# A change to a kernel

A Trainium2 kernel in raw Bass. Each change is traced through the code before it is run; then its result is given, and at the end why.

## The inputs

The reference program's inputs, by name, type and shape:

~~~text
x: float32 [1250, 512]
src: int32 [40000]
dst: int32 [40000]
edge_attr_128: float32 [40000, 128]
edge_weight: float32 [40000]
L0_gnn_wc: float32 [512, 512]
L0_gnn_wn: float32 [512, 512]
L0_gnn_bias: float32 [512]
L1_gnn_Wq: float32 [2, 512, 512]
L1_gnn_bq: float32 [2, 512]
L1_gnn_Wk: float32 [2, 512, 512]
L1_gnn_Wv: float32 [2, 512, 512]
L1_gnn_Wo: float32 [2, 512, 512]
L1_gnn_bo: float32 [2, 512]
L1_gnn_W1: float32 [2, 256, 512]
L1_gnn_b1: float32 [2, 256]
L1_gnn_W2: float32 [2, 512, 256]
L1_gnn_b2: float32 [2, 512]
L1_gnn_g1: float32 [2, 512]
L1_gnn_beta1: float32 [2, 512]
L1_gnn_g2: float32 [2, 512]
L1_gnn_beta2: float32 [2, 512]
L1_gnn_ln_g: float32 [512]
L1_gnn_ln_b: float32 [512]
L2_gnn_W: float32 [512, 512]
L2_gnn_b: float32 [512]
L3_gnn_W_edge: float32 [128, 512]
L3_gnn_b_edge: float32 [512]
L3_gnn_eps: float32 []
L3_gnn_W1: float32 [512, 1024]
L3_gnn_b1: float32 [1024]
L3_gnn_g1: float32 [1024]
L3_gnn_be1: float32 [1024]
L3_gnn_W2: float32 [1024, 512]
L3_gnn_b2: float32 [512]
L3_gnn_g2: float32 [512]
L3_gnn_be2: float32 [512]
L3_gnn_gA: float32 [512]
L3_gnn_bA: float32 [512]
L3_gnn_M1: float32 [512, 1024]
L3_gnn_M2: float32 [1024, 512]
L3_gnn_gB: float32 [512]
L3_gnn_bB: float32 [512]
~~~

## The kernel

This version passes the check below. Parts that the changes do not touch are left out, as marked.

~~~python
import collections
import concourse.bass as bass
from concourse import mybir
F32 = mybir.dt.float32
F32R = mybir.dt.float32r
F16 = mybir.dt.float16
BF16 = mybir.dt.bfloat16
I32 = mybir.dt.int32
U32 = mybir.dt.uint32
U16 = mybir.dt.uint16
ALU = mybir.AluOpType
ACT = mybir.ActivationFunctionType
AX = mybir.AxisListType.X
P = 128
N = 1250
D = 512
E = 40000
NB = -(-N // P)
NP = NB * P
KC = D // P
# ... lines 21 to 35 left out
H = 8
DH = D // H
HP = H // 2
# ... lines 39 to 56 left out
class Region:
    times = collections.Counter()
    def __init__(self, nc, start, end):
        self.nc, self.at, self.end = nc, start, end
    def take(self, name, shape, dt):
        size = {F32: 4, F32R: 4, I32: 4, U32: 4, F16: 2, BF16: 2, U16: 2}[dt]
        for n in shape[1:]:
            size *= n
        Region.times[name] += 1
        again = f"_{Region.times[name]}" if Region.times[name] > 1 else ""
        t = self.nc.alloc_sbuf_tensor_at(name + again, shape, dt, offset=self.at)
        self.at += -(-size // 32) * 32
        assert self.at <= self.end, (name, self.at, self.end)
        return t
# ... lines 71 to 81 left out
    def variance(self, dve, me, ready, first=0, end=None):
        dve.wait_ge(me.sem, me.n)
        dve.tensor_scalar(self.var[:, first:end], self.mean_var[:, first:end, 1], EPS, None, ALU.add).then_inc(ready, 1)
    def invert(self, dve, me, first=0, end=None):
# ... lines 86 to 99 left out
def constants(pool, k, made):
    pool.memset(k.ident[:], 0.0).then_inc(made, 1)
    pool.memset(k.before[:], 1.0).then_inc(made, 1)
    pool.memset(k.ones[:], 1.0).then_inc(made, 1)
    pool.wait_ge(made, 3)
    pool.affine_select(out=k.ident[:], in_=k.ident[:], compare_op=ALU.not_equal, fill=1.0,
                       base=0, pattern=[[-1, P]], channel_multiplier=1).then_inc(made, 1)
    pool.affine_select(out=k.before[:], in_=k.before[:], compare_op=ALU.is_gt, fill=0.0,
                       base=0, pattern=[[1, P]], channel_multiplier=-1).then_inc(made, 1)
    pool.iota(k.node_row[:], pattern=[[1, NP]], base=0, channel_multiplier=0,
              allow_small_or_imprecise_dtypes=True).then_inc(made, 1)
    pool.iota(k.row128[:], pattern=[[1, P]], base=1, channel_multiplier=0,
              allow_small_or_imprecise_dtypes=True).then_inc(made, 1)
    pool.iota(k.row128f[:], pattern=[[1, P]], base=1, channel_multiplier=0,
              allow_small_or_imprecise_dtypes=True).then_inc(made, 1)
    pool.iota(k.groups_row[:], pattern=[[1, NPAIR + 2]], base=0, channel_multiplier=0,
              allow_small_or_imprecise_dtypes=True).then_inc(made, 1)
    pool.iota(k.pad_rows[:], pattern=[[0, 1]], base=0, channel_multiplier=1,
              allow_small_or_imprecise_dtypes=True).then_inc(made, 1)
    pool.iota(k.part_of[:], pattern=[[0, 1]], base=0, channel_multiplier=1,
              allow_small_or_imprecise_dtypes=True).then_inc(made, 1)
    pool.wait_ge(made, 11)
    pool.tensor_scalar(k.pad_rows[:], k.pad_rows[:], float(last_rows(NB - 1)), 1.0, ALU.is_ge, ALU.mult).then_inc(made, 1)
    pool.iota(k.row_of_each[:], pattern=[[1, P], [0, GT]], base=1, channel_multiplier=0,
              allow_small_or_imprecise_dtypes=True).then_inc(made, 1)
# ... lines 125 to 144 left out
def scatter_edges(pool, first, edge_pos, rec, slots_dram, slots, scattered, tile_placed):
    for n, c in enumerate(range(first, EC)):
# ... lines 147 to 154 left out
def sort_edges(nc, k, a):
    S = nc.alloc_semaphore
    made, cleared, loaded, prefilled = S("const_made"), S("edges_cleared"), S("edges_loaded"), S("slots_prefilled")
# ... lines 158 to 186 left out
    rings.end = is_in_at
# ... lines 188 to 212 left out
    with nc.Block() as block:
        T, THROUGH, AHEAD, M, PAIRS, FROM = range(6)
# ... lines 215 to 240 left out
        def _(pool):
            constants(pool, k, made)
# ... lines 243 to 259 left out
        def _(dve):
# ... lines 261 to 275 left out
            dve.wait_ge(made, PART_MADE)
# ... lines 277 to 295 left out
            def offsets():
                dve.wait_ge(offsets_ready, 2)
                me.then(dve.tensor_tensor_scan(row(THROUGH), k.ones[:, 0:NK3], ps_tot[:, 0:NK3], 0.0, ALU.mult, ALU.add))
                me.then(dve.tensor_tensor(row(AHEAD), row(THROUGH), ps_tot[:, 0:NK3], ALU.subtract))
                me.then(dve.scalar_tensor_tensor(in_block[:], by_block(THROUGH)[:, :, 2], float(GE - 1), by_block(AHEAD)[:, :, 0], ALU.add, ALU.subtract))
# ... lines 301 to 305 left out
                me.then(dve.scalar_tensor_tensor(base_b[:], first_group, float(GE), by_block(AHEAD)[:, :, 0], ALU.mult, ALU.subtract))
                me.then(dve.tensor_tensor(by_block(M), by_block(AHEAD), of_block(base_b[:]), ALU.add))
                me.then(dve.scalar_tensor_tensor(row(M), row(M), -1.0, ps_off[:, 0:NK3], ALU.add, ALU.add))
            scanned, terms = [], 0
            for b in range(NK3):
                if b == NK3 * 3 // 4:
                    dve.wait_ge(prefilled, 16)
                scanned.append(me.mark(dve.tensor_tensor_scan(prefix[:, b, :], one_row[:], is_in[:, b, :], 0.0, ALU.mult, ALU.add)))
# ... lines 314 to 342 left out
            dve.wait_ge(made, ROWS_MADE)
# ... lines 344 to 348 left out
            start = by_block(AHEAD)[:, :, 0]
            me.mark(dve.tensor_tensor(span_f[:, 0, :].rearrange("p (b t) -> p b t", t=3), by_block(AHEAD), of_block(start), ALU.subtract))
# ... lines 351 to 383 left out
            def turn_of(j, first):
                return ps_rows[:, j, first:first + NPAIR].rearrange("p (i u) -> p i u", u=2)[:, :, 0]
            def pair_words():
                dve.wait_ge(pair_rows_made, 1)
                me.mark(dve.tensor_copy(k.tile0[:], ps_rows[:, 0, 0:NPAIR]))
                me.then(dve.tensor_copy(key_row[:], turn_of(1, 0)))
                me.mark(dve.tensor_copy(k.words[:, 0:NPAIR // 2, 0], turn_of(3, 1)))
                me.mark(dve.scalar_tensor_tensor(k.words[:, 0:NPAIR // 2, 1], key_row[:], 512.0, turn_of(2, 2), ALU.mult, ALU.add))
# ... lines 392 to 412 left out
            for q, part in enumerate(MOVED):
# ... lines 414 to 428 left out
        def _(pe):
# ... lines 430 to 441 left out
            def sum_terms(first, end):
                for b in range(first, end):
                    pe.wait_ge(terms_made, b + 1)
                    m = pe.matmul(ps_pos, k.ident[:], prefix[:, b, :], start=(b == 0), stop=(b == NK3 - 1))
                return m
            pe.wait_ge(made, TRIANGLE_MADE)
            pe.wait_ge(x_loaded, 32)
            for b in range(NB):
# ... lines 450 to 455 left out
                for c in range(KC):
                    t = pe.transpose(ps_d[:, b % DENSE, c * P:(c + 1) * P], k.alpha[:, b, c * P:(c + 1) * P], k.ident[:])
# ... lines 458 to 465 left out
            for c in range(PE_COLS):
# ... lines 467 to 476 left out
                if n == 2 * NB:
                    pe.wait_ge(alpha_summed, NB - 2)
                    pe.wait_ge(pair_values_made, 1)
                    for j in range(4):
                        m = pe.matmul(ps_rows[:, j, :], of_pair[:, j:j + 1], k.ident[:], start=True, stop=True)
# ... lines 482 to 486 left out
        def _(act):
            act.wait_ge(loaded, 48)
            act.copy(k.rec[:, :, 0], src_i[:]).then_inc(rec_copied, 1)
            act.copy(k.rec[:, :, 2], ew_s[:]).then_inc(rec_copied, 1)
            act.copy(ew_high[:], ew_s[:]).then_inc(w_high_made, 1)
            for b in range(NB):
                act.wait_ge(x_transposed, b + 1)
                act.copy(xt[:, :, b * P:(b + 1) * P], ps_d[:, b % DENSE, :].rearrange("p (c n) -> p c n", c=KC)).then_inc(xt_copied, 1)
            def copy_beta(n):
                act.wait_ge(dense_done, n + 1)
                act.copy(k.beta[:, n, :], ps_d[:, dense_bank(n), :])
                act.copy(k.beta_whole[:, n, :], ps_d[:, dense_bank(n), :]).then_inc(beta_copied, 1)
# ... lines 499 to 516 left out
            act.copy(pe_w[:], ps_p[:, 3, :]).then_inc(high_copied, 1)
            for i in range(CLEARED - BY_DVE_LAST - BY_POOL):
                act.activation(acc_c[:, i, :], k.node_row[:, 0:512], ACT.Copy, scale=0.0)
            for q, (part, to) in enumerate(zip(MOVED, (k.src_idx, k.slot_dst, k.id_idx))):
                act.wait_ge(merged, q + 1)
                act.copy(to[:], slots[:, :, part])
ROUND = 1.5 * 2.0 ** 23
def take_ids_apart(nc, k, pool, parts):
    me = Steps(nc, pool, "numbers_pool")
    number, above, below = (parts[:, q, :] for q in range(3))
    def divide(x, by):
        me.then(pool.tensor_scalar(above, x, 1.0 / by, -(by - 1) / 2 / by, ALU.mult, ALU.add))
        me.then(pool.tensor_scalar(above, above, ROUND, None, ALU.add))
        me.then(pool.tensor_scalar(above, above, -ROUND, None, ALU.add))
        me.then(pool.tensor_scalar(below, above, -float(by), None, ALU.mult))
        me.then(pool.tensor_tensor(x, x, below, ALU.add))
# ... lines 533 to 536 left out
    divide(number, 512)
    add_to_number(EC)
    divide(k.slot_dst[:], 256)
    add_to_number(8 * EC)
    me.then(pool.tensor_copy(k.id_idx[:], number))
def edge_matrices(nc, k, features):
    S = nc.alloc_semaphore
# ... lines 544 to 551 left out
    features.places(nc, beside)
    acc_c, acc_a = (m[:].rearrange("p b n -> p (b n)") for m in (k.acc_c, k.acc_a))
    words = k.words[:].rearrange("p i h -> p (i h)").bitcast(I32)
    with nc.Block() as block:
        @block.gpsimd
        def _(pool):
            take_ids_apart(nc, k, pool, parts)
            features.gather(pool, 0, GATHERED[0])
        @block.vector
        def _(dve):
# ... lines 562 to 579 left out
            def add(g, u, block_of, third, following=None):
                to = dve.snap(block_of * NP + third * C3)
                dve.wait_ge(added, g * 2 + 4)
                for c, acc in enumerate((acc_c, acc_a)):
                    dve.wait_ge(chunk_done, g * 2 + c + 5)
                    rows = acc[:, bass.ds(to, C3)]
                    dve.tensor_tensor(rows, k.bank[:, 2 * u + c, 0:C3], rows, ALU.add).then_inc(added, 1)
# ... lines 587 to 636 left out
                        m.then_inc(chunk_done, 1)
class Features:
    def __init__(self, nc, k, a):
        S = nc.alloc_semaphore
        self.k, self.a = k, a
        self.passed = S("features_passed")
        self.got, self.saved = [S(f"features_got{u}") for u in range(FRING)], [S(f"features_saved{u}") for u in range(FRING)]
# ... lines 644 to 649 stand in the diff
                gate(pool, self.saved[u], 16 * times, self.passed)
            for t in range(g * GT, (g + 1) * GT):
                pool.indirect_dma_start(out=self.rows[:, u, t % GT * ED:(t % GT + 1) * ED], out_offset=None, in_=self.a.edge_attr_128,
# ... lines 653 to 662 stand in the diff
    gamma_done, y_done, sources_summed, sources_counted = S("gamma_done"), S("y0_done"), S("sources_summed"), S("sources_counted")
    var_ready, dev_ready, x1_ready, x1_stored = S("var0_ready"), S("dev0_ready"), S("x1_ready"), S("x1_stored")
    x1t_done, x1t_copied = S("x1t_transposed"), S("x1t_copied")
    minus_made, absent = S("minus_one_made"), S("absent_masked")
    beta_split, high_made, low_made = S("beta_split"), S("count_high_made"), S("count_low_made")
    counts_above, logs_made, logs_masked = S("counts_above"), S("logs_made"), S("logs_masked")
    GAMMAS, COUNTED = 6, 2
    ROWS = 3
    TURNED = Q_RING
# ... lines 672 to 674 left out
    r = Region(nc, k.acc_end - 4 * NB * NP, k.tail - 4 * KC * NP)
# ... lines 676 to 684 left out
    after_weights = Region(nc, following.wq_at + 4 * KC * D + 8 * KC * D, k.tail - 4 * KC * NP)
    inv = after_weights.take("inv0", [P, NB], F32)
    norm = Norm(nc, after_weights, "norm0", NB)
    over_x1t = Region(nc, k.tail - 4 * KC * NP, k.tail)
# ... lines 689 to 693 left out
    with nc.Block() as block:
        @block.gpsimd
        def _(pool):
# ... lines 697 to 704 left out
            for s in range(NB):
                pool.wait_ge(high_made, s + 1)
                if s >= 2:
                    pool.wait_ge(gamma_done, s - 1)
                pool.tensor_tensor(count_low[:, s % 2], k.acc_c[:, :, s * P:(s + 1) * P], high_of(s).bitcast(F32), ALU.subtract).then_inc(low_made, 1)
        @block.tensor
        def _(pe):
            for s in range(NB):
                if s >= 2:
                    pe.wait_ge(at_copied, s - 1)
                for b in range(NB):
                    t = pe.transpose(k.bank[:, 4 * (s % 2) + b // 4, b % 4 * P:(b % 4 + 1) * P], k.acc_a[:, b, s * P:(s + 1) * P], k.ident[:])
                t.then_inc(at_turned, 1)
            for s in range(NB):
# ... lines 719 to 725 left out
                pe.wait_ge(high_made, s + 1)
# ... lines 727 to 732 left out
                pe.wait_ge(low_made, s + 1)
# ... lines 734 to 742 left out
            for b in range(NB):
# ... lines 744 to 746 left out
                for c in range(KC):
                    t = pe.transpose(k.bank[:, TURNED[b % len(TURNED)], c * P:(c + 1) * P], y[:, b, c * P:(c + 1) * P], k.ident[:])
# ... lines 749 to 756 left out
        def _(act):
            def high(s):
                act.copy(high_of(s), k.acc_c[:, :, s * P:(s + 1) * P]).then_inc(high_made, 1)
            high(0)
            act.wait_ge(minus_made, 2)
            for s in range(NB):
# ... lines 763 to 765 left out
                act.copy(at_rows[:, s % ROWS, 0:2 * 512].rearrange("p (b n) -> p b n", n=512), k.bank[:, 4 * (s % 2):4 * (s % 2) + 2, :])
                act.copy(at_rows[:, s % ROWS, 2 * 512:NP], k.bank[:, 4 * (s % 2) + 2, 0:NP - 2 * 512]).then_inc(at_copied, 1)
# ... lines 768 to 770 left out
            for s in range(NB):
# ... lines 772 to 780 left out
                if s + 3 < NB:
                    act.wait_ge(gamma_done, s + 2)
                    act.wait_ge(low_made, s + 2)
# ... lines 784 to 787 left out
            for b in range(NB):
# ... lines 789 to 792 left out
                columns, turned_rows = slice(b * P, (b + 1) * P), k.bank[:, TURNED[b % len(TURNED)], :].rearrange("p (c n) -> p c n", c=KC)
                act.copy(following.x_high[:, :, columns], turned_rows).then_inc(following.x_high_made, 1)
                act.copy(k.x1t[:, :, columns], turned_rows).then_inc(x1t_copied, 1)
# ... lines 796 to 798 left out
        def _(dve):
# ... lines 800 to 816 left out
            me.mark(dve.tensor_copy(inv[:, 0:NB - 1], k.bank[:, 7, 0:NB - 1]))
            me.then(dve.tensor_tensor(inv[:, NB - 1:NB], k.bank[:, 7, NB - 1:NB], k.pad_rows[:], ALU.add))
            me.then(dve.reciprocal(inv[:], inv[:]))
            for s in range(NB):
                log_counts(s)
                dve.wait_ge(gamma_done, s + 1)
                dve.scalar_tensor_tensor(y[:, s, :], k.bank[:, s % GAMMAS, :], inv[:, s:s + 1], y[:, s, :], ALU.mult, ALU.add).then_inc(y_done, 1)
# ... lines 824 to 830 left out
            for b in range(NB):
# ... lines 832 to 834 left out
                columns = slice(b * P, (b + 1) * P)
                dve.wait_ge(following.x_high_made, b + 1)
                dve.wait_ge(x1t_copied, b + 1)
                dve.tensor_tensor(following.x_low[:, :, columns], k.x1t[:, :, columns], following.x_high[:, :, columns].bitcast(F32),
# ... lines 839 to 858 left out
def exact(pe, to, left, right, chunks, arrive=None):
    for n, c in enumerate(chunks):
# ... lines 861 to 866 left out
def turned(pe, k, bank, rows, j, n):
    for o in range(n):
        t = pe.transpose(k.bank[:, bank, o * P:(o + 1) * P], rows[:, o, j * P:(j + 1) * P], k.ident[:])
# ... lines 870 to 876 left out
def project_state(nc, k, at):
    S = at.sem
    at.w_turned, at.w_high, at.w_low = S("wqkv_turned"), S("wqkv_high"), S("wqkv_low")
    at.x_high_made, at.x_full_made, at.x_low_made = S("px_high_made"), S("px_full_made"), S("px_low_made")
    at.v_loaded, at.v_turned, at.v_ready = S("vectors_loaded"), S("vectors_turned"), S("vectors_ready")
    at.q_done, at.k_done, at.val_done = S("q_done"), S("k_done"), S("v_done")
    at.q_copied, at.k_copied, at.v_high_made, at.v_low_made = S("q_copied"), S("k_copied"), S("v_high_made"), S("v_low_made")
    at.bq_scaled = S("bq_scaled")
    at.split, at.saved = S("qk_split"), S("qk_saved")
    r = Region(nc, at.temps, k.tail - 4 * KC * NP)
    at.high, at.low = r.take("qk_high", [P, 2, NP], F32R), r.take("qk_low", [P, 2, NP], F32R)
    at.x_high, at.x_low = r.take("px_high", [P, KC, NP], F32R), r.take("px_low", [P, KC, NP], F32R)
    r_rows_a = r.at
    assert r_rows_a == at.wq_at
    w_a = Region(nc, at.wq_at + 4 * KC * D, k.tail - 4 * KC * NP).take("wqkv_a", [P, 2, KC, D], F32R)
    at.whole = Region(nc, at.val_start, at.temps).take("qk_whole", [P, 2, NP], F32)
    r = Region(nc, at.temps - 4 * KC * D - 8 * KC * D, at.temps)
    w_b, rows_b = r.take("wqkv_b", [P, 2, KC, D], F32R), r.take("wqkv_rows_b", [P, KC, D], F32)
    at.w_rows, at.w_in = (at.wq_rows, rows_b, at.wq_rows), (w_a, w_b, w_a)
# ... lines 896 to 902 left out
def project_sync(sp, k, at):
    sp.wait_ge(at.w_turned, KC)
    at.load_w(sp, at.w_rows[2], 2)
    for n in range(2 * HP):
        sp.wait_ge(at.split, n + 1)
        sp.dma_start(k.qk_dram[2 * (n // HP), n % HP], at.high[:, n % 2, :].bitcast(F32)).then_inc(at.saved, 16)
        sp.dma_start(k.qk_dram[2 * (n // HP) + 1, n % HP], at.low[:, n % 2, :].bitcast(F32)).then_inc(at.saved, 16)
# ... lines 910 to 912 left out
def turn_weight(pe, k, at, j, c):
# ... lines 914 to 918 left out
    turned(pe, k, n % 2, at.w_rows[j], c, KC).then_inc(at.w_turned, 1)
def weight_high(act, k, at, j, c):
    act.wait_ge(at.w_turned, j * KC + c + 1)
    act.copy(at.w_in[j][:, 0, c, :], k.bank[:, (j * KC + c) % 2, :]).then_inc(at.w_high, 1)
# ... lines 923 to 926 left out
def project_tensor(pe, k, at, bank_free, by_blocks):
    def part(n, i):
        o, (first, wide) = n % 12 // 3, EVEN[n % 3]
# ... lines 930 to 935 left out
    pe.transpose(k.bank[:, 7, 0:at.NV], at.vec_rows[0:at.NV, :], k.ident[0:at.NV, 0:at.NV]).then_inc(at.v_turned, 1)
# ... lines 937 to 959 left out
        before = n - AHEAD_Q
# ... lines 961 to 976 left out
def project_scalar(act, k, at):
# ... lines 978 to 982 left out
        first, wide = EVEN[n % 3]
# ... lines 984 to 987 left out
    for n in range(12):
# ... lines 989 to 991 left out
        first, wide = EVEN[n % 3]
        act.copy(at.whole[:, n // 3 % 2, first:first + wide], k.bank[:, Q_RING[(12 + n) % AHEAD_Q], 0:wide]).then_inc(at.k_copied, 1)
        if 0 <= 12 + n - V_TURNS < KC:
            weight_high(act, k, at, 2, 12 + n - V_TURNS)
    act.wait_ge(at.split, 2 * HP)
    for b in range(NB):
        act.wait_ge(at.val_done, b + 1)
        for u in range(2):
            act.copy(at.val_high(u)[:, :, b, :],
                     k.bank[:, Q_RING[(24 + b) % AHEAD_Q], :].rearrange("p (h u d) -> p h u d", u=2, d=DH)[:, :, u, :]).then_inc(at.v_high_made, 1)
def project_vector(dve, me, k, at):
# ... lines 1003 to 1007 left out
    for n in range(2 * HP):
        dve.wait_ge(at.q_copied if n < HP else at.k_copied, 3 * (n % HP) + 3)
# ... lines 1010 to 1013 left out
        if n % HP == 1:
            for c in range(KC):
                weight_low(dve, k, at, 1 + n // HP, c)
    for b in range(NB):
        dve.wait_ge(at.v_high_made, 2 * b + 2)
        for u in range(2):
            dve.tensor_tensor(at.val_low(u)[:, :, b, :],
                              k.bank[:, Q_RING[(24 + b) % AHEAD_Q], :].rearrange("p (h u d) -> p h u d", u=2, d=DH)[:, :, u, :],
                              at.val_high(u)[:, :, b, :].bitcast(F32), ALU.subtract).then_inc(at.v_low_made, 1)
BLOCKS = H * NB
THIRD = EVEN[0][1]
# ... lines 1025 to 1037 stand in the diff
    loaded, keys, queries, queries_low = at.loaded, at.keys, at.queries, at.queries_low
# ... lines 1039 to 1062 stand in the diff
        v0 = DH * (h % 2)
        return v0, DH - v0, at.agg[v0:v0 + DH, h // 2, at0:at0 + 2 * P], slice(m % 2 * 2 * P, (m % 2 + 1) * 2 * P)
    at.wo_rows_at(at.val_start + 4 * NB * P * (H - 3))
    spread_all = Region(nc, at.val_start + 4 * NB * P, at.temps).take("inv_spread", [P, HP, NB, P], F32)
    def spread_inv(pair):
        return spread_all[:, pair, :, :]
# ... lines 1069 to 1075 stand in the diff
                if h >= 2:
                    sp.wait_ge(scored, place["scores", (h - 1) * NB - 1] + 1)
                at.load_tiles(sp, h)
            sp.wait_ge(half_done, 2 * HALF * (H - 1))
            at.load_wo(sp, 0)
        @block.tensor
        def _(pe):
            def scores(n):
                h, b = n // NB, n % NB
                u = h % 2
                if b == 0:
                    for j in range(6):
                        pe.wait_ge(loaded[u][j], 16 * (h // 2 + 1))
                i = place["scores", n]
                if i:
                    pe.wait_ge(taken, i)
                for c in range(3):
                    at0 = c * THIRD
                    to = k.bank[:, c, 0:THIRD]
                    pe.matmul(to, queries[:, u, b * P:(b + 1) * P], keys[:, u, at0:at0 + THIRD], start=True, stop=False)
                    m = pe.matmul(to, queries_low[:, u, b * P:(b + 1) * P], keys[:, u, at0:at0 + THIRD], start=False, stop=True)
                m.then_inc(scored, 1)
            def spread(pair):
                pe.wait_ge(inv_ready, pair + 1)
                pe.wait_ge(taken, place["spread", pair])
# ... lines 1101 to 1114 stand in the diff
                pe.wait_ge(low_made, 2 * (2 * m + 1) + u + 1)
                if u == 0 and m:
                    pe.wait_ge(batch_added, m)
                to = k.bank[:, 3, m % 2 * 2 * P:(m % 2 + 1) * 2 * P]
                for j in range(HALF):
                    v, slot = at.val[:, h, u * HALF + j, :], (2 * m + u) % 3
# ... lines 1121 to 1143 stand in the diff
            def exp(n):
                act.wait_ge(taken, place["scores", n] + 1)
                if n == 0:
                    act.wait_ge(pads_zeroed, 1)
                rows = p[:, n % AHEAD, 0:SCORES]
# ... lines 1149 to 1159 stand in the diff
                    act.wait_ge(batch_added, m)
                v0, s0, _, columns = batch_rows(m)
                act.copy(rest[v0:v0 + DH, :], k.bank[s0:s0 + DH, 3, columns]).then_inc(rest_copied, 1)
            exp(0)
            exp(1)
            for n in range(steps):
                if n < BLOCKS:
                    high_part(n, 0)
                if n >= 3 and n % 2 == 1:
                    copy_rest((n - 3) // 2)
                if n < BLOCKS:
# ... lines 1171 to 1176 stand in the diff
            def take(n):
# ... lines 1178 to 1190 stand in the diff
                v0, _, rows, columns = batch_rows(m)
                dve.tensor_tensor(rows, k.bank[v0:v0 + DH, 3, columns], rest[v0:v0 + DH, :], ALU.add).then_inc(batch_added, 1)
            def invert(pair):
                dve.wait_ge(exp_done, 2 * NB * (pair + 1))
                me.then(dve.tensor_scalar(inv[:, pair % 2], sums[:, pair % 2], 1e-16, None, ALU.add))
                me.then(dve.reciprocal(inv[:, pair % 2], inv[:, pair % 2]))
                dve.tensor_copy(spread_inv(pair).rearrange("p b (u d) -> p b u d", u=2), inv[:, pair % 2].unsqueeze(3).to_broadcast([P, NB, 2, DH])).then_inc(inv_ready, 1)
            def divide(pair):
                dve.wait_ge(batch_added, 2 * HALF * (pair + 1))
                i = place["spread", pair]
                dve.wait_ge(scored, i + 1)
# ... lines 1202 to 1226 stand in the diff
    w_loaded, rows, w_turned, w_copied = at.wo_loaded, at.wo_rows, S("wo12_turned"), S("wo12_copied")
    o_done, o_added, f_done, f_added, h_done, h_copied = S("o_done"), S("o_added"), S("f_done"), S("f_added"), S("h_done"), S("h_copied")
    var_ready, dev_ready, x_ready = S("bn_var_ready"), S("bn_dev_ready"), S("bn_x_ready")
    r = Region(nc, at.wo_rows_end, at.wq_at)
    wo = r.take("wo_in", [P, KC, D], F32)
    w1 = r.take("w1_in", [P, KC, FF], F32)
# ... lines 1233 to 1236 left out
    FP = FF // P
# ... lines 1238 to 1240 left out
    turns = [(0, c, KC, wo[:, c, :]) for c in range(KC)] + [(1, c, FP, w1[:, c, :]) for c in range(KC)] + [(2, c, KC, w2[:, c, :]) for c in range(FP)]
    with nc.Block() as block:
# ... lines 1243 to 1255 left out
        def _(pool):
# ... lines 1257 to 1260 left out
            for n, (first, end) in enumerate(BATCHES):
# ... lines 1262 to 1265 left out
        def _(pe):
            def turn(first, end):
                for n, (j, c, o, to) in list(enumerate(turns))[first:end]:
# ... lines 1269 to 1272 left out
                    turned(pe, k, n % 2, rows[j], c, o).then_inc(w_turned, 1)
# ... lines 1274 to 1291 left out
            product(wo, at.agg, KC, KC, o_done, o_added, None, lambda: turn(KC, len(turns)), OTHERS)
            pe.wait_ge(w_copied, len(turns))
# ... lines 1294 to 1303 left out
        def _(act):
            def copies(first, end):
                for n, (j, c, o, to) in list(enumerate(turns))[first:end]:
                    act.wait_ge(w_turned, n + 1)
                    act.copy(to, k.bank[:, n % 2, 0:o * P]).then_inc(w_copied, 1)
# ... lines 1309 to 1312 left out
            for o in range(KC):
                root(0, o)
                if o == 0:
                    copies(KC, len(turns))
# ... lines 1317 to 1324 left out
            if following:
                act.copy(following.x_high[:, :, W3:NP], k.x1t[:, :, W3:NP])
# ... lines 1327 to 1339 left out
        def _(dve):
            me = Steps(nc, dve, at.sem("finish_dve"))
            def add_and_norm(done, added, bias, gain, beta, turn):
                def normalise(o):
# ... lines 1344 to 1347 left out
                    made = dve.tensor_tensor(shift[:, o:o + 1], at.vec[:, beta + o:beta + o + 1], shift[:, o:o + 1], ALU.subtract)
                    if turn and following:
                        made.then_inc(affine_ready, 1)
                        return
                    me.then(made)
                    dve.tensor_scalar(k.x1t[:, o, 0:W3], k.x1t[:, o, 0:W3], scale[:, o:o + 1], shift[:, o:o + 1], ALU.mult, ALU.add).then_inc(x_ready, 1)
                def lower(o):
                    for j, (first, wide) in enumerate(PIECES if o == KC - 1 else ((0, NP),)):
# ... lines 1356 to 1383 left out
def layer_state(nc, k, a, l):
    at = Names()
    def sem(name):
        return nc.alloc_semaphore(f"{name}_{l}")
    at.sem, at.l = sem, l
    at.BO, at.G1, at.BETA1, at.B1, at.B2, at.G2, at.BETA2, at.NV = 4, 8, 12, 16, 18, 22, 26, 30
    r = Region(nc, k.layers_start, k.tail - 4 * KC * NP)
    at.vec_rows = r.take("vec_rows", [at.NV, P], F32)
    at.vec = r.take("vec", [P, at.NV], F32)
    at.bq = r.take("bq8", [P, KC], F32)
    at.agg = Region(nc, r.at, k.tail).take("agg_t", [P, HP, NP], F32)
    at.agg_end = r.at + 4 * HP * NP
    at.val_start = r.at + 4 * NP
    r = Region(nc, at.val_start, k.tail - 4 * KC * NP)
    at.val = r.take("val", [P, H, NB, P], F32R)
    at.temps = r.at
    by_parity = at.val[:].rearrange("p (h u) b n -> p h u b n", u=2)
    at.val_high = lambda u: by_parity[:, :, u, :, u * DH:(u + 1) * DH]
    at.val_low = lambda u: by_parity[:, :, u, :, (1 - u) * DH:(2 - u) * DH]
    at.loaded = [[sem(f"tile{u}{j}_loaded") for j in range(6)] for u in range(2)]
    def tiles(start, low_start):
        r = Region(nc, start, low_start)
        at.keys, at.queries = r.take("keys", [P, 2, NP], F32R), r.take("queries", [P, 2, NP], F32R)
        at.tiles_end, at.low_tiles_start = r.at, low_start
        r = Region(nc, low_start, k.tail - 4 * KC * NP)
        at.queries_low = r.take("queries_low", [P, 2, NP], F32R)
        at.low_tiles_end = r.at
    def load_tiles(sp, h):
        u, pair = h % 2, h // 2
        rows = slice(DH * u, DH * (u + 1))
        for j, (to, kind) in enumerate(((at.keys[0:DH, u, :], 2), (at.keys[DH:P, u, :], 3),
                                        (at.queries[0:DH, u, :], 0), (at.queries[DH:P, u, :], 0),
                                        (at.queries_low[0:DH, u, :], 1), (at.queries_low[DH:P, u, :], 1))):
            sp.dma_start(to.bitcast(F32), k.qk_dram[kind, pair, rows, :]).then_inc(at.loaded[u][j], 16)
    at.tiles, at.load_tiles = tiles, load_tiles
    at.wo_loaded = [sem(f"wo12_loaded{j}") for j in range(3)]
    def wo_rows(start):
        r = Region(nc, at.agg_end, start)
        small = [r.take(f"wo12_rows{j}", [P, n, m], F32) for j, n, m in ((1, FF // P, D), (2, KC, FF))]
        r = Region(nc, start, k.tail - 4 * KC * NP)
        at.wo_rows = [r.take("wo12_rows0", [P, KC, D], F32)] + small
        at.wo_rows_end = r.at
# ... lines 1426 to 1428 left out
    at.wo_rows_at, at.load_wo = wo_rows, load_wo
    at.wq_at = at.temps + 2 * 4 * 2 * NP + 2 * 4 * KC * NP
    at.wq_rows = Region(nc, at.wq_at, k.tail - 4 * KC * NP).take("wqkv_rows_a", [P, KC, D], F32)
    at.w_loaded = [sem(f"wqkv_loaded{j}") for j in range(3)]
    def load_w(sp, rows, j):
        w = (a.L1_gnn_Wq, a.L1_gnn_Wk, a.L1_gnn_Wv)[j]
        sp.dma_start(rows[:], w[bass.ds(l, 1), :, :].rearrange("l (o p) i -> p (l o) i", p=P)).then_inc(at.w_loaded[j], 16)
    at.load_w = load_w
    project_state(nc, k, at)
    return at
def layer1(nc, k, a, features, states, entry):
    for l, at in enumerate(states):
        attend(nc, k, a, l, at, features)
        finish_layer(nc, k, a, l, at, states[l + 1] if l + 1 < LAYERS else None, entry)
ERING = 4
def message_weights(nc, k):
    m = Names()
    S = nc.alloc_semaphore
    m.w_loaded, m.eps_loaded, m.got_e = S("we_loaded"), S("eps_loaded"), [S(f"got_e{u}") for u in range(ERING)]
    m.w_split, m.one_set, m.eps_added = S("we_split"), S("one_set"), S("eps_added")
    r = Region(nc, k.tail - 4 * KC * NP, k.tail)
# ... lines 1450 to 1454 left out
    m.features = k.features_dram.rearrange("g p n -> (g p) n")
    def load(sp, g, r):
        sp.dma_start(m.ea[:, r].rearrange("p j n -> p (j n)"),
                     m.features[bass.ds(g * P, P), :]).then_inc(m.got_e[r], 16)
    m.load = load
    return m
def entry_of_layer2(nc, k):
    entry = Names()
    S = nc.alloc_semaphore
    entry.x1_loaded, entry.rows_loaded, entry.x1b_ready = [S(f"x1_loaded{n}") for n in range(len(BATCHES))], [S(f"entry_row_loaded{j}") for j in range(2)], S("x1b_ready")
    entry.end = k.tail - 4 * KC * NP
    entry.at = entry.end - 4 * NB * D - 2 * 4 * D
# ... lines 1467 to 1470 left out
def load_entry(sp, k, a, entry):
    sp.dma_start(entry.shift[:], row_of(a.L1_gnn_ln_b)).then_inc(entry.rows_loaded[0], 16)
    for n, (first, end) in enumerate(BATCHES):
# ... lines 1474 to 1476 left out
def layer2(nc, k, a, messages, entry):
    S = nc.alloc_semaphore
# ... lines 1479 to 1501 left out
    r = Region(nc, k.tail, ARENA_END)
    raw, weights = r.take("at_raw", [P, TILES, NB, P], F32), r.take("at", [P, TILES, 2, NB, P], F32R)
    h_high = r.take("h_high", [P, NB, D], F32R)
    with nc.Block() as block:
# ... lines 1506 to 1538 left out
        def _(pe):
            for b in range(NB):
                if b >= 4:
                    pe.wait_ge(z_copied, b - 3)
                for c in range(KC):
                    t = pe.transpose(k.bank[:, b % 4, c * P:(c + 1) * P], k.x1t[:, c, b * P:(b + 1) * P], k.ident[:])
                t.then_inc(turned_back, 1)
            pe.wait_ge(w_loaded, 16)
            for first, end in NORM_BATCHES:
                for b in range(first, end):
# ... lines 1549 to 1551 left out
                    for c in range(KC):
                        t = pe.transpose(k.bank[:, b % 4, c * P:(c + 1) * P], z[:, b, c * P:(c + 1) * P], k.ident[:])
# ... lines 1554 to 1569 left out
        def _(act):
            def copy_back(first, end):
                for b in range(first, end):
                    act.wait_ge(turned_back, b + 1)
                    act.copy(z[:, b, :], k.bank[:, b % 4, :]).then_inc(z_copied, 1)
# ... lines 1575 to 1582 left out
            def copy_turned(b):
                act.wait_ge(x2t_done, b + 1)
                act.copy(xt[:, :, b * P:(b + 1) * P], k.bank[:, b % 4, :].rearrange("p (c n) -> p c n", c=KC)).then_inc(x2t_copied, 1)
# ... lines 1586 to 1589 left out
            def split_weights(b):
# ... lines 1591 to 1593 left out
                act.copy(weights[:, b % TILES, 0], raw[:, b % TILES]).then_inc(at_high_made, 1)
# ... lines 1595 to 1599 left out
            for n, (first, end) in enumerate(NORM_BATCHES):
# ... lines 1601 to 1617 left out
            for n, (first, end) in enumerate(last_batches):
# ... lines 1619 to 1622 left out
        def _(dve):
# ... lines 1624 to 1627 left out
            for n, (first, end) in enumerate(NORM_BATCHES):
# ... lines 1629 to 1658 left out
            dve.tensor_scalar(messages.minus_r[:], k.ident[:], -1.0, None, ALU.mult).then_inc(messages.w_split, 1)
# ... lines 1660 to 1665 left out
            for n, (first, end) in enumerate(last_batches):
# ... lines 1667 to 1688 left out
def edge_messages(nc, k, a, messages):
    S = nc.alloc_semaphore
# ... lines 1691 to 1694 left out
    r = Region(nc, k.agg_end, k.tail - 4 * KC * NP)
# ... lines 1696 to 1703 left out
    agg = k.agg[:].rearrange("p b f -> p (b f)")
    with nc.Block() as block:
# ... lines 1706 to 1725 left out
        def _(pe):
            def turn(g, v):
                u, r = v % 2, v % ERING
                pe.wait_ge(got_e[r], ((g - r) // ERING + 1) * 16 if isinstance(g, int) else (g - v) * (16 // ERING) + (v // ERING + 1) * 16)
                for j in range(GT):
                    t = pe.matmul(k.bank[:, u, j * P:(j + 1) * P], ea[:, r, j, :], k.ident[:], is_transpose=True, start=(j == 0), stop=False,
# ... lines 1732 to 1777 left out
        def _(act):
            def copy_high(i, u, first=False):
# ... lines 1780 to 1783 left out
                act.copy(et[:, u, 0, :], k.bank[:, u, :]).then_inc(e_high, 1)
            def copy_low(i, u):
                g = i * 2 + u
                act.wait_ge(e_rest, g + 1)
                act.copy(et[:, u, 1, :], k.bank[:, u, :]).then_inc(e_low, 1)
# ... lines 1789 to 1824 left out
        def _(dve):
# ... lines 1826 to 1830 left out
            def add_sum(g, u):
# ... lines 1832 to 1834 left out
                rows = agg[:, bass.ds(to, D)]
                dve.tensor_tensor(rows, k.bank[:, 6 + u, :], rows, ALU.add).then_inc(agg_added, 1)
# ... lines 1837 to 1853 left out
            dve.tensor_scalar(agg, k.x3[:].rearrange("p b f -> p (b f)"), messages.one_eps[:], None, ALU.mult).then_inc(agg_added, 2)
# ... lines 1855 to 1866 left out
def widen(nc, k, a):
    S = nc.alloc_semaphore
# ... lines 1869 to 1883 left out
    plan = [("product", b) for b in range(NB)]
    for n, (_, end) in enumerate(BATCHES):
# ... lines 1886 to 1888 left out
    turns = [item[1:] for item in plan if item[0] == "turn"]
    with nc.Block() as block:
# ... lines 1891 to 1903 left out
        def _(pe):
# ... lines 1905 to 1911 left out
            pe.transpose(k.bank[:, 7, 0:4 * KC], vec_rows[:], k.ident[0:4 * KC, 0:4 * KC]).then_inc(vec_turned, 1)
# ... lines 1913 to 1936 left out
        def _(act):
            for b in range(NB):
                if b >= 2 and b % 2 == 0:
                    c = b // 2 - 1
                    act.wait_ge(w_loaded[c], 16)
                    act.copy(w[:, 0, c, :], raw[:, c, :]).then_inc(w_high, 1)
                act.wait_ge(h_turned, b + 1)
                act.copy(k.wide_t[:, b, 0, 0:KC, :], k.bank[:, b % 4, :].rearrange("p (c n) -> p c n", c=KC)).then_inc(h_high, 1)
# ... lines 1945 to 2002 left out
def finish_model(nc, k, a, out):
    S = nc.alloc_semaphore
# ... lines 2005 to 2023 left out
    rows = [r.take(f"row32_{j}", [P, D], F32) for j in range(3)]
    r.at = rows_at + 4 * (NB - 8) * 2 * KC * P
# ... lines 2026 to 2062 left out
    with nc.Block() as block:
# ... lines 2064 to 2157 left out
        def _(act):
# ... lines 2159 to 2162 left out
            for j in range(KC):
                act.wait_ge(w_loaded[j], 16)
                act.copy(w[:, 0, 2 * j:2 * j + 2, :], raw[:, 2 * j:2 * j + 2, :]).then_inc(w_high, 1)
            for kind, n in order:
# ... lines 2167 to 2171 left out
                elif kind == "second":
# ... lines 2173 to 2177 left out
                    if n == 0:
                        act.wait_ge(w_low, KC)
                        for c in range(KC):
                            act.wait_ge(m1_loaded[c], 16)
                            act.copy(m1[:, 0, c, :], m1_raw[:, c, :]).then_inc(m1_high, 1)
                elif kind == "turn":
# ... lines 2184 to 2189 left out
                    act.copy(turned_rows(n)[:, 0], turned_full[:, n % 2]).then_inc(h_high, 1)
                elif kind == "piece":
# ... lines 2192 to 2201 left out
                    if n < KC:
                        act.wait_ge(done[0], NB)
                        act.wait_ge(m2_loaded[n], 16)
                        act.copy(w[:, 0, 2 * n:2 * n + 2, :], m2_raw[:, 2 * n:2 * n + 2, :]).then_inc(m2_high, 1)
# ... lines 2206 to 2208 left out
        def _(dve):
            me = Steps(nc, dve, "finish_model_dve")
            def first_norm(which, span, step):
                first, end = span
                norm, banks = norms[which][0], (tuple(range(8)), last_banks)[which]
                for b in range(first, end):
                    dve.wait_ge(done[which], b + 1)
                    dve.tensor_tensor(y[:, b, :], k.bank[:, banks[b % 8], :], y[:, b, :] if which else rows[0][:], ALU.add).then_inc(added[which], 1)
# ... lines 2217 to 2244 left out
            dve.wait_ge(rows_loaded, 16 * len(rows))
# ... lines 2246 to 2269 left out
def program(nc, a, out):
# ... lines 2271 to 2280 left out
    k.ident = r.take("ident", [P, P], F32)
# ... lines 2282 to 2290 left out
    k.before = r.take("before", [P, P], F32)
# ... lines 2292 to 2314 left out
    k.tail = ARENA_END - 2 * 2 * NB * NP
# ... lines 2316 to 2321 left out
    features = Features(nc, k, a)
# ... lines 2323 to 2337 left out
    k.agg = r.take("agg", [P, NB, D], F32)
# ... lines 2339 to 2365 left out
~~~

## The check

Each version is built for the chip and then run in the instruction-level simulator with its race detector on. The run must end, and the outputs must be finite and agree with the reference within bounds. A version can fail by a data race, a semaphore race, a deadlock, NaN or inf, wrong values, a read of memory that it has not written, or a refusal by the build. The simulator fills memory that was never written with NaN and refuses most reads of bytes that still belong to an earlier tile. The race detector takes semaphore waits and drains, with what follows from them, as order. Queue order serves between TensorE's matmuls and transposes, except in the row-tile case below; on another engine it does not order a compute instruction's write after an earlier compute instruction's read, whatever the distance. It also counts as data races, when nothing orders them, two engines on one PSUM bank and 32-partition quadrant, reads included; two matmuls from different row tiles of one tiling mode into one bank and quadrant; and two Pool instructions in which different Q7 cores both read or both write the same 16 partitions, the cores being counted from each operand's start partition. A wait on an engine's compute instruction covers its earlier compute instructions. Most reads of SBUF or PSUM bytes last written under another tensor's name are refused, padding included.

## Change 1, to the kernel above

~~~diff
--- before.py
+++ after.py
@@ -644,6 +644,9 @@
     def places(self, nc, rows_at):
         self.rows = rows_at.take("feature_rows", [P, FRING, GT * ED], F32)
     def gather(self, pool, first, end):
+        self.gather_groups(pool, first, end)
+        self.all_stored(pool, end)
+    def gather_groups(self, pool, first, end):
         for g in range(first, end):
             u, times = g % FRING, g // FRING
             if times:
@@ -653,10 +656,12 @@
                                         in_offset=bass.IndirectOffsetOnAxis(ap=self.k.id_idx[:, t:t + 1], axis=0)).then_inc(self.got[u], 16)
             gate(pool, self.got[u], 16 * GT * (times + 1), self.passed)
             pool.dma_start(self.k.features_dram[g, :, :], self.rows[:, u, :]).then_inc(self.saved[u], 16)
+    def all_stored(self, pool, end):
         for u in range(FRING):
             gate(pool, self.saved[u], 16 * len(range(u, end, FRING)), self.passed)
 FRING = 2
 GATHERED = (32, 60, NG)
+SCALED_BEHIND = (30, 53, 76)
 assert len(GATHERED) == LAYERS + 1
 def layer0(nc, k, a, following):
     S = nc.alloc_semaphore
@@ -1025,13 +1030,16 @@
 SCORES = 3 * THIRD
 HALF = NB // 2
 def score_plan():
+    return [("scores", n) for n in range(BLOCKS)] + [("spread", HP - 1)]
+SPREAD_BEHIND, INVERTED = 4, 1
+def turn_plan():
     plan = []
     for n in range(BLOCKS):
-        p = (n - (2 * NB + 5)) // (2 * NB)
-        if n >= 2 * NB + 5 and (n - (2 * NB + 5)) % (2 * NB) == 0:
-            plan.append(("spread", p))
-        plan.append(("scores", n))
-    plan.append(("spread", HP - 1))
+        behind = n - 2 * NB - SPREAD_BEHIND
+        for u in range(2):
+            plan.append(("p", n, u))
+            if behind >= 0 and behind % (2 * NB) in (0, 1) and u == 1:
+                plan.append(("inv", behind // (2 * NB), behind % (2 * NB)))
     return plan
 def attend(nc, k, a, l, at, features):
     S = at.sem
@@ -1039,24 +1047,30 @@
     scored, taken, exp_done = S("scored"), S("scores_taken"), S("exp_done")
     pads_zeroed, turned, high_made, low_made = S("p_pads_zeroed"), S("p_turned"), S("p_high_made"), S("p_low_made")
     half_done, rest_copied, batch_added = S("pv_half_done"), S("pv_rest_copied"), S("pv_batch_added")
-    inv_ready, pair_done = S("inv_ready"), S("pair_done")
+    inv_ready, inv_copied, pair_scaled = S("inv_ready"), S("inv_copied"), S("pair_scaled")
     r = Region(nc, at.tiles_end, at.low_tiles_start)
     AHEAD = 3
     p = r.take("p", [P, AHEAD, NP], F32)
     p_high = r.take("pt_high", [P, 3, HALF, 2 * P], F32R)
-    p_low = Region(nc, at.low_tiles_end, k.tail - 4 * KC * NP).take("pt_low", [P, 3, HALF, 2 * P], F32R)
-    rest = r.take("pv_rest", [P, 2 * P], F32)
+    over_low_tiles = Region(nc, at.low_tiles_end, k.tail - 4 * KC * NP)
+    p_low = over_low_tiles.take("pt_low", [P, 3, HALF, 2 * P], F32R)
+    rest = over_low_tiles.take("pv_rest", [P, 2 * P], F32)
     bound = r.take("bound", [P, 4], F32)
     sums, inv = r.take("sums", [P, 2, NB, 2], F32), r.take("inv_s", [P, 2, NB, 2], F32)
     features.places(nc, r)
+    inv_rows = r.take("inv_rows", [P, 2, HALF * P], F32)
     flat = k.bank[:].rearrange("p b n -> p (b n)")
     plan = score_plan()
     place = {item: i for i, item in enumerate(plan)}
+    turns = turn_plan()
+    turn_of = {item: i for i, item in enumerate(turns)}
     steps = BLOCKS + 2
+    inverse_behind = {turns[i - 1][1]: item[1:] for i, item in enumerate(turns) if item[0] == "inv"}
     def thirds(rows):
         return rows[:, 0:SCORES].rearrange("p (c n) -> p c n", n=THIRD)
     UNITS = 2
-    def unit(i):
+    def unit(item):
+        i = turn_of[item]
         return flat[:, (4 + i % UNITS * 2) * 512:(4 + i % UNITS * 2) * 512 + HALF * P]
     def batch_rows(m):
         h, at0 = m // HALF, m % HALF * 2 * P
@@ -1069,7 +1083,17 @@
     with nc.Block() as block:
         @block.gpsimd
         def _(pool):
-            features.gather(pool, GATHERED[l], GATHERED[l + 1])
+            first, end = GATHERED[l], GATHERED[l + 1]
+            for pair in range(HP - 1):
+                until = first + (end - first) * SCALED_BEHIND[pair] // BLOCKS
+                features.gather_groups(pool, first, until)
+                first = until
+                pool.wait_ge(inv_copied, 2 * (pair + 1))
+                pool.wait_ge(batch_added, 2 * HALF * (pair + 1))
+                rows = at.agg[:, pair, :]
+                pool.tensor_tensor(rows, rows, inv_rows[:].rearrange("p u n -> p (u n)"), ALU.mult).then_inc(pair_scaled, 1)
+            features.gather_groups(pool, first, end)
+            features.all_stored(pool, end)
         @block.sync
         def _(sp):
             for h in range(1, H):
@@ -1101,14 +1125,23 @@
                 for b in range(NB):
                     t = pe.transpose(flat[:, b * P:(b + 1) * P], spread_inv(pair)[:, b, :], k.ident[:])
                 t.then_inc(scored, 1)
+            def unit_free(item):
+                i = turn_of[item]
+                if i >= UNITS:
+                    kind, n, u = turns[i - UNITS]
+                    pe.wait_ge(low_made if kind == "p" else inv_copied, 2 * n + u + 1)
             def turn(n, u):
                 if u == 0:
                     pe.wait_ge(exp_done, n + 1)
-                i = 2 * n + u
-                if i >= UNITS:
-                    pe.wait_ge(low_made, i - UNITS + 1)
+                unit_free(("p", n, u))
                 for j in range(HALF):
-                    t = pe.transpose(unit(i)[:, j * P:(j + 1) * P], p[:, n % AHEAD, (u * HALF + j) * P:(u * HALF + j + 1) * P], k.ident[:])
+                    t = pe.transpose(unit(("p", n, u))[:, j * P:(j + 1) * P], p[:, n % AHEAD, (u * HALF + j) * P:(u * HALF + j + 1) * P], k.ident[:])
+                t.then_inc(turned, 1)
+            def turn_inverse(pair, u):
+                pe.wait_ge(inv_ready, pair + 1)
+                unit_free(("inv", pair, u))
+                for j in range(HALF):
+                    t = pe.transpose(unit(("inv", pair, u))[:, j * P:(j + 1) * P], spread_inv(pair)[:, u * HALF + j, :], k.ident[:])
                 t.then_inc(turned, 1)
             def values(m, u):
                 h = m // HALF
@@ -1121,23 +1154,19 @@
                     pe.matmul(to, v, p_high[:, slot, j, :], start=(u == 0 and j == 0), stop=False)
                     x = pe.matmul(to, v, p_low[:, slot, j, :], start=False, stop=(u == 1 and j == HALF - 1))
                 x.then_inc(half_done, 1)
-            following = iter(plan)
-            for item in range(AHEAD):
-                scores(next(following)[1])
+            for n in range(AHEAD):
+                scores(n)
             for n in range(steps):
                 if n < BLOCKS:
                     turn(n, 0)
-                if n + AHEAD < BLOCKS:
-                    kind, i = next(following)
-                    if kind == "spread":
-                        spread(i)
-                        kind, i = next(following)
                 if n >= 2:
                     values((n - 2) // 2, n % 2)
                 if n < BLOCKS:
                     turn(n, 1)
                 if n + AHEAD < BLOCKS:
-                    scores(i)
+                    scores(n + AHEAD)
+                if n in inverse_behind:
+                    turn_inverse(*inverse_behind[n])
             spread(HP - 1)
         @block.scalar
         def _(act):
@@ -1149,11 +1178,16 @@
                 act.activation(rows, rows, ACT.Exp, bias=bound[:, n % 4:n % 4 + 1], scale=-1.0,
                                accum_out=sums[:, n // (2 * NB) % 2, n % NB, n // NB % 2:n // NB % 2 + 1]).then_inc(exp_done, 1)
             def high_part(n, u):
-                act.wait_ge(turned, 2 * n + u + 1)
+                act.wait_ge(turned, turn_of["p", n, u] + 1)
                 made = 2 * (n // 2) + u
                 if n % 2 == 0 and made >= 3:
                     act.wait_ge(half_done, made - 2)
-                act.copy(p_high[:, made % 3, :, n % 2 * P:(n % 2 + 1) * P], unit(2 * n + u).rearrange("p (j n) -> p j n", n=P)).then_inc(high_made, 1)
+                act.copy(p_high[:, made % 3, :, n % 2 * P:(n % 2 + 1) * P], unit(("p", n, u)).rearrange("p (j n) -> p j n", n=P)).then_inc(high_made, 1)
+            def copy_inverse(pair, u):
+                act.wait_ge(turned, turn_of["inv", pair, u] + 1)
+                if pair:
+                    act.wait_ge(pair_scaled, pair)
+                act.copy(inv_rows[:, u, :], unit(("inv", pair, u))).then_inc(inv_copied, 1)
             def copy_rest(m):
                 act.wait_ge(half_done, 2 * m + 2)
                 if m:
@@ -1171,6 +1205,8 @@
                     high_part(n, 1)
                 if n + 2 < BLOCKS:
                     exp(n + 2)
+                if n in inverse_behind:
+                    copy_inverse(*inverse_behind[n])
         @block.vector
         def _(dve):
             me = Steps(nc, dve, at.sem("attend_dve"))
@@ -1178,13 +1214,13 @@
                 i = place["scores", n]
                 dve.wait_ge(scored, i + 1)
                 if n >= AHEAD:
-                    dve.wait_ge(turned, 2 * (n - AHEAD) + 2)
+                    dve.wait_ge(turned, turn_of["p", n - AHEAD, 1] + 1)
                 dve.tensor_tensor_reduce(out=thirds(p[:, n % AHEAD, :]), in0=k.bank[:, 0:3, 0:THIRD], in1=thirds(k.log_counts[:, n % NB, :]),
                                          scale=-1.0, scalar=-NEVER / 2, op0=ALU.add, op1=ALU.min, accum_out=bound[:, n % 4:n % 4 + 1]).then_inc(taken, 1)
             def low_part(n, u):
                 dve.wait_ge(high_made, 2 * n + u + 1)
                 made, columns = 2 * (n // 2) + u, slice(n % 2 * P, (n % 2 + 1) * P)
-                dve.tensor_tensor(p_low[:, made % 3, :, columns], unit(2 * n + u).rearrange("p (j n) -> p j n", n=P),
+                dve.tensor_tensor(p_low[:, made % 3, :, columns], unit(("p", n, u)).rearrange("p (j n) -> p j n", n=P),
                                   p_high[:, made % 3, :, columns].bitcast(F32), ALU.subtract).then_inc(low_made, 1)
             def add(m):
                 dve.wait_ge(rest_copied, m + 1)
@@ -1202,25 +1238,19 @@
                 rows = at.agg[:, pair, :]
                 dve.tensor_tensor(rows, rows, flat[:, 0:NP], ALU.mult).then_inc(taken, 1)
             dve.memset(p[:, :, SCORES:NP], 0.0).then_inc(pads_zeroed, 1)
-            following = iter(plan)
-            for item in range(AHEAD):
-                take(next(following)[1])
+            for n in range(AHEAD):
+                take(n)
             for n in range(steps):
-                if n + AHEAD < BLOCKS:
-                    kind, i = next(following)
-                    if kind == "spread":
-                        divide(i)
-                        kind, i = next(following)
                 if n < BLOCKS:
                     low_part(n, 0)
                 if n >= 3 and n % 2 == 1:
                     add((n - 3) // 2)
                 if n < BLOCKS:
                     low_part(n, 1)
-                if n > 1 and n % (2 * NB) == 1:
+                if n > 1 and n % (2 * NB) == INVERTED:
                     invert(n // (2 * NB) - 1)
                 if n + AHEAD < BLOCKS:
-                    take(i)
+                    take(n + AHEAD)
             divide(HP - 1)
 def finish_layer(nc, k, a, l, at, following, entry):
     S = at.sem
~~~

### Trace

1. Hunks in order.
 - `gather` splits into `gather_groups` and `all_stored`; `SCALED_BEHIND` is new.
 - `score_plan` becomes 80 scores plus `("spread", 3)`. `turn_plan` orders the users of the banks 4-7 units.
 - Semaphores: `pair_done` goes, `inv_copied` and `pair_scaled` come. `rest` moves behind `p_low`; `inv_rows` is new.
 - Pool scales pairs 0-2 of `at.agg` between gathers.
 - PE: `unit_free`, `turn_inverse`; the mid-loop spreads go.
 - Act: `copy_inverse`, new `turned` counts. DVE: new `turned` count in `take`; the mid-loop divides go.

2. Gather ranges. `until` uses the updated `first`. For l=0, 32..60: pair 0 until 32+28*30//80=42, pair 1 until 42+18*53//80=53, pair 2 until 53+7*76//80=59, then 59..60. Is a group lost or repeated? No: the ranges abut. The uneven split changes only pace. The sequence of gates and DMAs is the former one, and `all_stored(pool, end)` closes it.

3. Score counts. `place["scores", n]`=n and `place["spread", 3]`=80. `scores(n)` waits `taken >= n`; `take(n)` waits `scored >= n+1`; the last spread waits `taken >= 80` and `divide(3)` waits `scored >= 81`. The sync engine waits `scored >= (h-1)*10`, the end of head h-2, before loading over that tile slot. `turn_inverse` increments `turned`, not `scored`, so these counts hold.

4. Turn order. `behind`=n-24, so inverse items follow p(24,1), p(25,1), p(44,1), p(45,1), p(64,1), p(65,1). Numbers: p24 is 48 and 49, inv(0,0) 50, p25 is 51 and 52, inv(0,1) 53, p26 is 54 and 55. PE issues turn(n,0), values, turn(n,1), scores, `turn_inverse`, the same order. Last: p79 has 158+6=164 and 165. `turned >= turn_of+1` therefore names the right turn for Act and DVE.

5. Unit reuse. Even items use banks 4-5, odd ones 6-7, 640 columns each. Is a unit overwritten before its readers finish? Item 50 waits on item 48, `low_made >= 49`; low parts come after high parts through `high_made`, so both readers are done. Item 51 waits `low_made >= 50`. Item 52 waits `inv_copied >= 1`, item 54 waits `low_made >= 52`, item 55 waits `inv_copied >= 2`. The inverse unit has only Act as reader. The two units share no bank, so the PSUM bank rule of the Trainium skill (guard by bank and quadrant) is met.

6. Deadlock at n=24. PE waits `inv_ready >= 1`. DVE's `invert(0)` runs at n=21 behind low parts and `add(9)`, needing `exp_done` 20, all earlier. Item 50 also needs low(24,0), whose chain is high(24,0) and turn 48, issued earlier. Act reaches `copy_inverse(0,0)` after exp(26), which needs take(26) at DVE n=23. PE n=25 turn(25,1) then needs `inv_copied` 1; Act can deliver it once `turned` is 51. At n=44 Act also waits `pair_scaled >= 1`: Pool needs its gathers, `inv_copied` 2 and `batch_added` 10 (add(9), DVE n=21). None depends on n=44. Pair 2 at n=64 needs `batch_added` 20 (n=41). Pool for pair 2 needs `batch_added` 30 (n=61). No cycle.

7. Aliases. `agg_t` begins 5120 bytes before `val_start`: pair 1 lies on val head 0, pair 2 on head 1, pair 3 on head 2. `inv_spread` begins at head 1: spread 0 on head 1, spread 1 on head 2, 2 on head 3, 3 on head 4. Does `invert(0)` overwrite val head 1 in use? Its last use is values(9,1), n=21; `add(9)` precedes `invert(0)` and waits `rest_copied` 10, which waits `half_done` 20. Closed.

8. Is spread 0 overwritten by agg pair 2 before PE reads it? The first such write is add(20) at n=43, behind `half_done` 42 from PE, issued after the transposes of n=24 and 25. Spread 1 is read at n=44 and 45, and pair 3 is first written by add(30) at n=63. Closed. The wo rows start at val head 5, where spread 3 ends.

9. DVE write-after-read on `inv`. `invert(2)` rewrites slot 0, read by the `tensor_copy` of `invert(0)`, and the divide that waited behind it is gone. Is it still ordered? The copy increments `inv_ready`, PE waits on it at n=24, PE later increments `scored` in scores(28), and DVE waits for that in take(28), long before n=61. `invert(3)` against `invert(1)` goes the same way through n=44.
 - `sums`: exp(40) waits `taken` 41 from take(40), issued after `invert(0)`, whose later step depends on the sum read. Closed.

10. Pool's operation. Operands are SBUF F32, [128,1280], all starting at partition 0, so each Q7 core keeps its own 16 partitions; no PSUM operand, which the Trainium skill's GPSIMD reference forbids. `inv_rows` is written by Act under that name, both halves, before `inv_copied >= 2*(pair+1)`. Refill for pair 1 waits `pair_scaled >= 1` and for pair 2 `>= 2`. Agg rows are complete: ten adds per pair, `batch_added >= 10*(pair+1)`. DVE meanwhile writes other pairs.

11. Values. `spread_inv` holds inv[p, b, u] over 64 columns; its transpose puts (u,d) on partitions and nodes on columns, and half u of `inv_rows` holds blocks 5u..5u+4. That matches agg partitions DH*(h%2). Pair 3 still goes through banks 0-2 and `divide(3)`. Each pair is scaled once.

12. `rest`. Each copy writes the 64 partitions that `add` reads, with the old `batch_added` and `rest_copied` waits; it sits past `p_low`, clear of `queries_low`.
 - Space: the main region grows by 5120-1024=4096 bytes, the low one by 1024. The `at.tiles` call is left out, so no total can be formed. The semaphore count rises by one per layer, with names suffixed by layer.

13. After attend, `finish_layer` reads agg pairs 0-2, now last written by Pool. Pool's block also contains that write, and the DVE's last write crosses the same Block boundary. The boundary's mechanics are not printed, but it must already order the final `divide`, which no printed wait covers.

14. Forecast. The riskiest new access is Pool's in-place scaling of agg beside DVE adds and the shared spread bytes. `pool.wait_ge(batch_added, 2 * HALF * (pair + 1))`, `inv_copied` and `pair_scaled` close it. No fault was found; the residual risk is an unseen space total. The version should pass.

Verdict before the run: it passes the check (chance of passing: 84 in 100).

### Result

The version passed the check. It also gave the right result on a Trainium2 chip.

## Why change 1 passed

A near version failed with a data race:

~~~text
RaceCondition: Single-core race (core 0)
READ(inv_rows_7753) without proper synchronization with prior op WRITE(agg_t_85) which is DVE instruction #1997, but this READ is only synchronized with DVE instructions through #1996.
Prior Instruction I-11828 : DVE TensorTensor wait:S[pv_rest_copied_0]>=12 out=[dt.float32@agg_t_85_set+1536:[[5120, 64], [1, 256]]] in=[dt.float32@bank_set+1792:[[4096, 64], [1, 256]], dt.float32@pv_rest_7744_set:[[256, 64], [1, 256]]] op=AluOpType.add  update:S[pv_batch_added_0]++1
[cut]
~~~

From that version to this one:

~~~diff
--- before.py
+++ after.py
@@ -1053,9 +1053,11 @@
     p = r.take("p", [P, AHEAD, NP], F32)
     p_high = r.take("pt_high", [P, 3, HALF, 2 * P], F32R)
-    p_low = Region(nc, at.low_tiles_end, k.tail - 4 * KC * NP).take("pt_low", [P, 3, HALF, 2 * P], F32R)
-    rest = r.take("pv_rest", [P, 2 * P], F32)
+    over_low_tiles = Region(nc, at.low_tiles_end, k.tail - 4 * KC * NP)
+    p_low = over_low_tiles.take("pt_low", [P, 3, HALF, 2 * P], F32R)
+    rest = over_low_tiles.take("pv_rest", [P, 2 * P], F32)
     bound = r.take("bound", [P, 4], F32)
     sums, inv = r.take("sums", [P, 2, NB, 2], F32), r.take("inv_s", [P, 2, NB, 2], F32)
     features.places(nc, r)
+    inv_rows = r.take("inv_rows", [P, 2, HALF * P], F32)
     flat = k.bank[:].rearrange("p b n -> p (b n)")
     plan = score_plan()
@@ -1077,5 +1079,4 @@
     at.wo_rows_at(at.val_start + 4 * NB * P * (H - 3))
     spread_all = Region(nc, at.val_start + 4 * NB * P, at.temps).take("inv_spread", [P, HP, NB, P], F32)
-    inv_rows = Region(nc, at.val_start, at.val_start + 4 * NB * P).take("inv_rows", [P, 2, HALF * P], F32)
     def spread_inv(pair):
         return spread_all[:, pair, :, :]
~~~

The change adds a buffer that Pool reads late: `pool.tensor_tensor(rows, rows, inv_rows[:].rearrange("p u n -> p (u n)"), ALU.mult)`. Its place in SBUF is where the change could break most easily. `batch_added >= 10*(pair+1)` orders the pair being scaled, and nothing after it, so `inv_rows` must share no byte with a later pair of `agg`.

The near version took it from `Region(nc, at.val_start, at.val_start + 4 * NB * P)`. `agg` starts 5120 bytes before `val_start` and each pair takes 5120 bytes, so `inv_rows` lay exactly on pair 1.

The message names that conflict. Offset 1536 is 1280+256, columns 256 to 511 of pair 1, and `pv_rest_copied_0` >= 12 is `add(11)`. It runs at n=25. Pool's waits for pairs 1 and 2 are for 20 and 30 adds and would cover it, so the read is the one for pair 0, whose `batch_added` wait is for only ten adds.

In the passing version `inv_rows = r.take("inv_rows", [P, 2, HALF * P], F32)` follows `features.places(nc, r)`. `take` advances `self.at`, so it is disjoint from that region's other buffers. Moving `rest` behind `p_low` frees 1024 of the 5120 bytes. The start of `r` comes from an `at.tiles` call not printed; the clean run supports its separation from `agg`. The deciding rule comes from the code's addresses and the message: shared bytes that one engine writes and another reads need an order, made by waits or drains and what follows from them.

The trace in hindsight. The forecast was right. Steps 4 to 6 and 8 to 10 decide the order of turns, inverses and scaling, and their counts recompute: items 50 and 53, `inv_copied` 1 and 2, `batch_added` 10, 20, 30. Step 7 found that "Pair 1 lies on val head 0" but placed only `agg_t` and `inv_spread`; no step asked which live bytes `inv_rows` shares, the risk the near version met. Steps 10 and 12 treat only its writer and its 5120 bytes. Step 12 left the space total open and step 13 relied on an unprinted Block boundary; the passing build and run settle both.

To carry over. When a change adds a buffer that another engine reads late, compute its byte range against every tensor live until that read, including later slices of an accumulator, and check that each write to shared bytes, with every read of what it wrote, is ordered before the buffer is filled or after that read.
